# Re-timing the modulation steps across blocks and sharing the first block's high-part evacuation between the Scalar and Vector engines

A Trainium2 kernel in raw Bass, reviewed for correctness before it was run.

## The reference

~~~python
import numpy as np
import jax
import jax.numpy as jnp
def _softmax(x, axis=-1):
    return jax.nn.softmax(x, axis=axis)
def _gelu(x):
    return jax.nn.gelu(x, approximate=True)
def _silu(x):
    return jax.nn.silu(x)
def _sigmoid(x):
    return jax.nn.sigmoid(x)
def _layernorm(x, axis=-1, eps=1e-05):
    m = jnp.mean(x, axis=axis, keepdims=True)
    v = jnp.var(x, axis=axis, keepdims=True)
    return (x - m) / jnp.sqrt(v + eps)
def _scatter_add(tgt, idx, src, axis=0):
    return tgt.at[idx].add(src)
def _segment_sum(src, seg, n):
    return jax.ops.segment_sum(src, seg, n)
kernel_name = 'mk_adaln_ffn_d1_seqx_r4_ce48df'
def setup_inputs(seed: int=0):
    np.random.seed(seed)
    _w = jnp.asarray
    def _rec_inputs():
        import jax
        import jax.numpy as jnp
        _rk = jax.random.key(seed)
        x = -8.015e-05 + 0.9999 * jax.random.normal(jax.random.fold_in(_rk, 1), (64, 64, 512), jnp.float32)
        _lenS = 64 - jax.random.randint(jax.random.fold_in(_rk, 7), (64,), 0, max(1, 64 // 4) + 1, jnp.int32)
        _lenS2 = 64 - jax.random.randint(jax.random.fold_in(_rk, 8), (64,), 0, max(1, 64 // 4) + 1, jnp.int32)
        cond_1024 = 0.00191187 + 0.999416 * jax.random.normal(jax.random.fold_in(_rk, 11), (64, 256), jnp.float32)
        return (x, cond_1024)
    x, cond_1024 = _rec_inputs()
    def _L0_cond_setup():
        import jax, jax.numpy as jnp
        import numpy as np
        B, N, V_DIM, Q_DIM = (64, 100, 512, 256)
        key = jax.random.key(seed)
        k1, k2, k3, k4 = jax.random.split(key, 4)
        v = jax.random.normal(k1, (B, N, V_DIM), dtype=jnp.float32)
        q = jax.random.normal(k2, (B, Q_DIM), dtype=jnp.float32)
        W3 = jax.random.normal(k3, (Q_DIM, V_DIM), dtype=jnp.float32) * (1.0 / np.sqrt(Q_DIM))
        b3 = jnp.zeros((V_DIM,), dtype=jnp.float32)
        W2 = jax.random.normal(k4, (V_DIM, V_DIM), dtype=jnp.float32) * (1.0 / np.sqrt(V_DIM))
        b2 = jnp.zeros((V_DIM,), dtype=jnp.float32)
        return {'v': v, 'q': q, 'W3': W3, 'b3': b3, 'W2': W2, 'b2': b2}
    _L0_cond_all = _L0_cond_setup()
    _L0_cond_in = {k: v for k, v in _L0_cond_all.items() if k in ('W3', 'b3', 'W2', 'b2')}
    del _L0_cond_all
    def _L0_ffn_setup():
        import jax, jax.numpy as jnp
        import numpy as np
        BLOCK = 64
        def dequant4bit(q, scale):
            return (q.astype(jnp.float32) - 7.5) * jnp.repeat(scale, BLOCK, axis=1)
        key = jax.random.key(seed)
        ks = jax.random.split(key, 11)
        B, S, D, H, R = (4, 512, 512, 2048, 16)
        return {'x1': jax.random.normal(ks[0], (B, S, D), jnp.float32), 'w_up_q': jax.random.randint(ks[1], (H, D), 0, 16, dtype=jnp.int32), 'w_up_scale': jax.random.uniform(ks[2], (H, D // BLOCK), jnp.float32) * 0.02, 'b_up': jax.random.normal(ks[3], (H,), jnp.float32) * 0.01, 'w_up_lora_a': jax.random.normal(ks[4], (D, R), jnp.float32) * 0.02, 'w_up_lora_b': jax.random.normal(ks[5], (R, H), jnp.float32) * 0.02, 'w_down_q': jax.random.randint(ks[6], (D, H), 0, 16, dtype=jnp.int32), 'w_down_scale': jax.random.uniform(ks[7], (D, H // BLOCK), jnp.float32) * 0.02, 'b_down': jax.random.normal(ks[8], (D,), jnp.float32) * 0.01, 'w_down_lora_a': jax.random.normal(ks[9], (H, R), jnp.float32) * 0.02, 'w_down_lora_b': jax.random.normal(ks[10], (R, D), jnp.float32) * 0.02}
    _L0_ffn_all = _L0_ffn_setup()
    _L0_ffn_in = {k: v for k, v in _L0_ffn_all.items() if k in ('w_up_q', 'w_up_scale', 'b_up', 'w_up_lora_a', 'w_up_lora_b', 'w_down_q', 'w_down_scale', 'b_down', 'w_down_lora_a', 'w_down_lora_b')}
    del _L0_ffn_all
    return {'x': x, 'cond_1024': cond_1024, 'L0_cond_W3': _L0_cond_in['W3'], 'L0_cond_b3': _L0_cond_in['b3'], 'L0_cond_W2': _L0_cond_in['W2'], 'L0_cond_b2': _L0_cond_in['b2'], 'L0_ffn_w_up_q': _L0_ffn_in['w_up_q'], 'L0_ffn_w_up_scale': _L0_ffn_in['w_up_scale'], 'L0_ffn_b_up': _L0_ffn_in['b_up'], 'L0_ffn_w_up_lora_a': _L0_ffn_in['w_up_lora_a'], 'L0_ffn_w_up_lora_b': _L0_ffn_in['w_up_lora_b'], 'L0_ffn_w_down_q': _L0_ffn_in['w_down_q'], 'L0_ffn_w_down_scale': _L0_ffn_in['w_down_scale'], 'L0_ffn_b_down': _L0_ffn_in['b_down'], 'L0_ffn_w_down_lora_a': _L0_ffn_in['w_down_lora_a'], 'L0_ffn_w_down_lora_b': _L0_ffn_in['w_down_lora_b']}
def reference(x, cond_1024, L0_cond_W3, L0_cond_b3, L0_cond_W2, L0_cond_b2, L0_ffn_w_up_q, L0_ffn_w_up_scale, L0_ffn_b_up, L0_ffn_w_up_lora_a, L0_ffn_w_up_lora_b, L0_ffn_w_down_q, L0_ffn_w_down_scale, L0_ffn_b_down, L0_ffn_w_down_lora_a, L0_ffn_w_down_lora_b):
    import jax
    import jax.numpy as jnp
    def _L0_cond_ref(v, q, W3, b3, W2, b2):
        import jax, jax.numpy as jnp
        import numpy as np
        B, N, V_DIM, Q_DIM = (64, 100, 512, 256)
        q_emb = jax.nn.relu(q @ W3 + b3)
        n = v.shape[1]
        v_sum = jnp.sum(v, axis=1, keepdims=True)
        x = (n * v + v_sum) * q_emb[:, None, :]
        return jax.nn.relu(x @ W2 + b2)
    def _L0_ffn_ref(x1, w_up_q, w_up_scale, b_up, w_up_lora_a, w_up_lora_b, w_down_q, w_down_scale, b_down, w_down_lora_a, w_down_lora_b):
        import jax, jax.numpy as jnp
        import numpy as np
        BLOCK = 64
        def dequant4bit(q, scale):
            return (q.astype(jnp.float32) - 7.5) * jnp.repeat(scale, BLOCK, axis=1)
        w_up = dequant4bit(w_up_q, w_up_scale).T
        y1 = x1 @ w_up + b_up + x1 @ w_up_lora_a @ w_up_lora_b
        x2 = jax.nn.relu(y1)
        w_down = dequant4bit(w_down_q, w_down_scale).T
        y2 = x2 @ w_down + b_down + x2 @ w_down_lora_a @ w_down_lora_b
        return y2
    x = x + _L0_ffn_ref(_L0_cond_ref(x, cond_1024, L0_cond_W3, L0_cond_b3, L0_cond_W2, L0_cond_b2), L0_ffn_w_up_q, L0_ffn_w_up_scale, L0_ffn_b_up, L0_ffn_w_up_lora_a, L0_ffn_w_up_lora_b, L0_ffn_w_down_q, L0_ffn_w_down_scale, L0_ffn_b_down, L0_ffn_w_down_lora_a, L0_ffn_w_down_lora_b)
    return x
_drawn_inputs = setup_inputs
def setup_inputs(seed=0):
    import zlib
    import numpy as np
    out = dict(_drawn_inputs(seed))
    spreads = {'L0_cond_b3': (0.0, 0.1), 'L0_cond_b2': (0.0, 2.0)}
    factors = {'L0_ffn_b_up': 200.0, 'L0_ffn_b_down': 200.0}
    for name, (base, spread) in spreads.items():
        noise = np.random.default_rng([zlib.crc32(name.encode()), seed]).standard_normal(out[name].shape)
        drawn = base * np.exp(spread * noise) if base else spread * noise
        out[name] = jnp.asarray(drawn.astype(out[name].dtype))
    for name, factor in factors.items():
        out[name] = (out[name] * factor).astype(out[name].dtype)
    return out
~~~

## The kernel before

This version passed the check below.

~~~python
from contextlib import ExitStack
import concourse.bass as bass
from concourse import mybir
P = 128
QUAD = 32
BANK = 512
PARTS = 3
ALU = mybir.AluOpType
ACT = mybir.ActivationFunctionType
AXIS_X = mybir.AxisListType.X
F32 = mybir.dt.float32
F32R = mybir.dt.float32r
I32 = mybir.dt.int32
def adaln_ffn(nc, x, cond, w3, w2, biases, q_up, q_down, narrow, records, out):
    BLOCKS, _, KD, ROWS = x.shape
    KC, BATCH = cond.shape[1], cond.shape[2]
    D = KD * P
    NH = q_up.shape[1]
    SEQ = 64
    PER_BLOCK = ROWS // SEQ
    ZERO_POINT = 7.5
    X2_SLOTS, XM_SLOTS, FULL_SLOTS = 3, 2, 2
    LAG = 2
    HELD = NH - LAG
    EVACS = NH + KD
    GROUPS = [(0, 2), (2, 4), (4, 8), (8, 12), (12, NH)]
    ONE, PAIR, DOWN = range(3)
    pairs = [(PAIR, t, half) for t in range(2, NH, 2) for half in range(2)]
    downs = [(DOWN, t) for t in range(NH)]
    CHUNKS = [(ONE, 0), (ONE, 1)] + pairs[:2]
    for n in range(NH):
        CHUNKS += downs[n:n + 1] + pairs[n + 2:n + 3]
    UP_NEEDS = [1 + max(e for e, c in enumerate(CHUNKS) if c[0] != DOWN and c[1] == (t if t < 2 else t - t % 2))
                for t in range(NH)]
    DOWN_NEEDS = [1 + CHUNKS.index((DOWN, t)) for t in range(NH)]
    PRODUCTS = []
    for t in range(NH):
        PRODUCTS += [("up", t)] + [("down", t - LAG)] * (t >= LAG)
    AHEAD = 3
    MADE_AFTER = [[e for e in ([AHEAD + i] if i < 1 else [AHEAD + 1, AHEAD + 2] if i == 1 else [AHEAD + 1 + i])
                   if e < len(CHUNKS)] for i in range(len(PRODUCTS))]
    assert ROWS == BANK and BLOCKS >= 3 and KD == 4 and sum(map(len, MADE_AFTER)) == len(CHUNKS) - AHEAD
    SHIFT_AFTER = [("up", 4 + 2 * k) for k in range(KD)]
    MODULATE_AFTER = [("down", 4 + 2 * k - LAG) for k in range(KD)]
    SPLIT_AFTER = [("up", NH - 4 + k) for k in range(XM_SLOTS)]
    def records_needed(e):
        last = CHUNKS[e][1] + (CHUNKS[e][0] == PAIR)
        return next(g for g, (a, b) in enumerate(GROUPS) if a <= last < b) + 1
    with ExitStack() as ctx:
        base = (nc.sbuf_base + 63) // 64 * 64
        size = {}
        place = {}
        at = base
        for name, count in [
            ("w_up_hi", NH * D), ("w_up_lo", NH * D), ("w_down_hi", NH * D), ("w_down_lo", NH * D),
            ("w2_hi", KD * D), ("w2_lo", KD * D), ("x_in", KD * ROWS), ("res", KD * ROWS),
            ("xm_hi", XM_SLOTS * ROWS), ("xm_lo", XM_SLOTS * ROWS), ("x1_hi", KD * ROWS), ("x1_lo", KD * ROWS),
            ("x2_hi", X2_SLOTS * ROWS), ("x2_lo", X2_SLOTS * ROWS), ("full", FULL_SLOTS * ROWS),
            ("gate", KD * BATCH), ("sums", KD * PER_BLOCK), ("biases", biases.shape[1]), ("narrow", 3 * D),
        ]:
            place[name] = at
            at += (4 * count + 31) // 32 * 32
        ctx.enter_context(nc.sbuf_tensor("arena", [P, (at - nc.sbuf_base + 3) // 4 + 8], F32))
        def sb(name, shape, dt, over=None, skip=0):
            return nc.alloc_sbuf_tensor_at(name, shape, dt, offset=place[over or name] + skip)
        w_up_hi = sb("w_up_hi", [P, NH, KD, P], F32R)
        w_up_lo = sb("w_up_lo", [P, NH, KD, P], F32R)
        w_down_hi = sb("w_down_hi", [P, NH, D], F32R)
        w_down_lo = sb("w_down_lo", [P, NH, D], F32R)
        w2_hi = sb("w2_hi", [P, KD, D], F32R)
        w2_lo = sb("w2_lo", [P, KD, D], F32R)
        x_in = sb("x_in", [P, KD, ROWS], F32)
        res = sb("res", [P, KD, ROWS], F32)
        xm_hi = sb("xm_hi", [P, XM_SLOTS, ROWS], F32R)
        xm_lo = sb("xm_lo", [P, XM_SLOTS, ROWS], F32R)
        x1_hi = sb("x1_hi", [P, KD, ROWS], F32R)
        x1_lo = sb("x1_lo", [P, KD, ROWS], F32R)
        x2_hi = sb("x2_hi", [P, X2_SLOTS, ROWS], F32R)
        x2_lo = sb("x2_lo", [P, X2_SLOTS, ROWS], F32R)
        full = sb("full", [P, FULL_SLOTS, ROWS], F32)
        gate = sb("gate", [P, KD, BATCH], F32)
        sums = sb("sums", [P, KD, PER_BLOCK], F32)
        bias = sb("biases", [P, biases.shape[1]], F32)
        b_up, b_down = bias[:, 0:NH], bias[:, NH:NH + KD]
        b2, b3 = bias[:, NH + KD:NH + 2 * KD], bias[:, NH + 2 * KD:NH + 3 * KD]
        narrow_r = sb("narrow", [P, 3, D], F32R)
        lora_up, scale_down, lora_down = narrow_r[:, 0, :], narrow_r[:, 1, :], narrow_r[:, 2, :]
        codes_up = sb("codes_up", [P, NH, D], I32, over="w_up_lo")
        codes_down = sb("codes_down", [P, NH, D], I32, over="w_down_lo")
        REC = 3 * P
        REC_SKIP = 4 * NH * (D - REC)
        raw_narrow = sb("raw_narrow", [P, 4, D], F32, over="w_up_hi")
        raw_records = sb("raw_records", [P, NH, REC], F32, over="w_up_hi", skip=REC_SKIP)
        record = sb("record", [P, NH, REC], F32R, over="w_down_hi", skip=REC_SKIP)
        raw_w2 = sb("raw_w2", [P, KD, D], F32, over="w_down_hi")
        assert 4 * 4 * D <= REC_SKIP
        weight = sb("weight", [P, 2, D], F32, over="res")
        expand_up = sb("expand_up", [P, D], F32R, over="res", skip=2 * 4 * D)
        raw_w3 = sb("raw_w3", [P, KC, D], F32, over="x2_hi")
        raw_cond = sb("raw_cond", [P, KC, BATCH], F32, over="x2_lo")
        acc = [ctx.enter_context(nc.psum_tensor(f"acc{m}", [P, BANK], F32)) for m in range(KD)]
        up_ps = [ctx.enter_context(nc.psum_tensor(f"up_ps{m}", [P, BANK], F32)) for m in range(2)]
        scale_ps = ctx.enter_context(nc.psum_tensor("scale_ps", [P, BANK], F32))
        lora_ps = ctx.enter_context(nc.psum_tensor("lora_ps", [P, BANK], F32))
        w2_ps = [up_ps[0], up_ps[1], scale_ps, lora_ps]
        def sem(name):
            return ctx.enter_context(nc.semaphore(name))
        cond_loaded, bias_loaded, narrow_loaded = sem("cond_loaded"), sem("bias_loaded"), sem("narrow_loaded")
        w2_loaded = [sem(f"w2_loaded{k}") for k in range(KD)]
        record_loaded = [sem(f"record_loaded{g}") for g in range(len(GROUPS))]
        codes_loaded = [sem(f"codes_loaded{g}") for g in range(len(GROUPS))]
        x_loaded = [sem(f"x_loaded{k}") for k in range(KD)]
        res_loaded, out_stored = sem("res_loaded"), sem("out_stored")
        w2_cast, w2_split = sem("w2_cast"), sem("w2_split")
        narrow_cast, lora_up_split, lora_down_split, scale_down_split = (
            sem("narrow_cast"), sem("lora_up_split"), sem("lora_down_split"), sem("scale_down_split"))
        record_cast, record_split = sem("record_cast"), sem("record_split")
        gate_ready, gate_done = sem("gate_ready"), sem("gate_done")
        table_loaded = sem("table_loaded")
        scale_ready, lora_ready = sem("scale_ready"), sem("lora_ready")
        dequant_done, weight_full, weight_hi, weight_ready = (
            sem("dequant_done"), sem("weight_full"), sem("weight_hi"), sem("weight_ready"))
        summed, shifted, modulated = sem("summed"), sem("shifted"), sem("modulated")
        xm_hi_done, xm_split = sem("xm_hi_done"), sem("xm_split")
        w2_step_done = sem("w2_step_done")
        product_ready, relu_done, act_hi_done, act_split = (
            sem("product_ready"), sem("relu_done"), sem("act_hi_done"), sem("act_split"))
        down_done = sem("down_done")
        acc_done, out_ready = sem("acc_done"), sem("out_ready")
        def before(block):
            return KD + EVACS * block
        codes_up4 = codes_up[:].rearrange("p t (k h) -> p t k h", h=P)
        def part_of(e, up_weights, down_weights):
            form, t = CHUNKS[e][:2]
            if form == DOWN:
                return down_weights[:, t, :]
            if form == ONE:
                return up_weights[:, t].rearrange("p k h -> p (k h)")
            half = CHUNKS[e][2]
            return up_weights[:, t:t + 2, 2 * half:2 * half + 2, :].rearrange("p t k h -> p t (k h)")
        def like(e, bank):
            return bank[:].rearrange("p (t c) -> p t c", t=2) if CHUNKS[e][0] == PAIR else bank[:]
        def scratch(e):
            return like(e, weight[:, e % 2, :])
        block = ctx.enter_context(nc.Block())
        @block.sync
        def _(sp):
            def load_x(b):
                for k in range(KD):
                    sp.dma_start(x_in[:, k, :], x[b, :, k, :]).then_inc(x_loaded[k], 16)
            def load_res(b):
                sp.dma_start(res[:], x[b]).then_inc(res_loaded, 16)
            def store(b):
                for m in range(KD):
                    sp.wait_ge(out_ready, b * KD + m + 1)
                    sp.dma_start(out[b, :, m, :], res[:, m, :]).then_inc(out_stored, 16)
            def load_group(g):
                a, b = GROUPS[g]
                sp.dma_start(raw_records[:, a:b, :], records[:, a:b, :]).then_inc(record_loaded[g], 16)
            def load_codes(g):
                a, b = GROUPS[g]
                sp.dma_start(codes_up[:, a:b, :], q_up[:, a:b, :]).then_inc(codes_loaded[g], 16)
                sp.dma_start(codes_down[:, a:b, :], q_down[:, a:b, :]).then_inc(codes_loaded[g], 16)
            sp.dma_start(raw_w3[:], w3[:]).then_inc(cond_loaded, 16)
            for k in range(KD):
                sp.dma_start(x_in[:, k, :], x[0, :, k, :]).then_inc(x_loaded[k], 16)
                if k < KD - 1:
                    sp.dma_start(raw_w2[:, k, :], w2[:, k, :]).then_inc(w2_loaded[k], 16)
            sp.dma_start(raw_narrow[:], narrow[:]).then_inc(narrow_loaded, 16)
            load_group(0)
            sp.dma_start(raw_w2[:, KD - 1, :], w2[:, KD - 1, :]).then_inc(w2_loaded[KD - 1], 16)
            load_codes(0)
            for g in range(1, len(GROUPS)):
                load_group(g)
                load_codes(g)
            sp.wait_ge(xm_split, KD)
            load_x(1)
            sp.wait_ge(weight_ready, len(CHUNKS))
            load_res(0)
            store(0)
            with sp.Fori(1, BLOCKS - 1) as b:
                sp.wait_ge(xm_split, b * KD + KD)
                load_x(b + 1)
                sp.wait_ge(out_stored, b * (16 * KD))
                load_res(b)
                store(b)
            sp.wait_ge(out_stored, (BLOCKS - 1) * (16 * KD))
            load_res(BLOCKS - 1)
            store(BLOCKS - 1)
            sp.wait_ge(out_stored, BLOCKS * 16 * KD)
        @block.scalar
        def _(act):
            def relu_tile(source, bias_col, n, slot, hi):
                whole = full[:, slot % FULL_SLOTS, :]
                act.wait_ge(product_ready, n + 1)
                if not (isinstance(n, int) and n < FULL_SLOTS):
                    act.wait_ge(act_split, n - FULL_SLOTS + 1)
                act.activation(whole, source, ACT.Relu, bias=bias_col).then_inc(relu_done, 1)
                act.wait_ge(relu_done, n + 1)
                act.copy(hi, whole).then_inc(act_hi_done, 1)
            def weight_high(e):
                act.wait_ge(weight_full, e + 1)
                act.copy(part_of(e, w_up_hi, w_down_hi), scratch(e)).then_inc(weight_hi, 1)
            def cast_records(g):
                a, b = GROUPS[g]
                act.wait_ge(record_loaded[g], 16)
                act.copy(record[:, a:b, :], raw_records[:, a:b, :]).then_inc(record_cast, 1)
            act.dma_start(bias[:], biases[:]).then_inc(bias_loaded, 16)
            act.dma_start(raw_cond[:], cond[:]).then_inc(cond_loaded, 16)
            act.wait_ge(bias_loaded, 16)
            act.activation(sums[:, 0, 0:KD], b3, ACT.Relu).then_inc(table_loaded, 1)
            act.wait_ge(gate_ready, 1)
            act.activation(gate[:, 0, :], w2_ps[0][:, 0:BATCH], ACT.Relu, bias=b3[:, 0:1]).then_inc(gate_done, 1)
            for k in range(KD):
                if k > 0:
                    act.wait_ge(gate_ready, k + 1)
                    act.activation(gate[:, k, :], w2_ps[k][:, 0:BATCH], ACT.Relu, bias=b3[:, k:k + 1]).then_inc(gate_done, 1)
                if k < KD - 1:
                    act.wait_ge(w2_loaded[k], 16)
                    act.copy(w2_hi[:, k, :], raw_w2[:, k, :]).then_inc(w2_cast, 1)
            act.wait_ge(narrow_loaded, 16)
            act.copy(expand_up[:], raw_narrow[:, 0, :]).then_inc(narrow_cast, 1)
            act.copy(lora_up, raw_narrow[:, 1, :]).then_inc(narrow_cast, 1)
            cast_records(0)
            act.wait_ge(w2_loaded[KD - 1], 16)
            act.copy(w2_hi[:, KD - 1, :], raw_w2[:, KD - 1, :]).then_inc(w2_cast, 1)
            act.copy(narrow_r[:, 1:3, :], raw_narrow[:, 2:4, :]).then_inc(narrow_cast, 1)
            cast_records(1)
            weight_high(0)
            for m in range(KD):
                relu_tile(acc[m][:], b2[:, m:m + 1], m, m, x1_hi[:, m, :])
            cast_records(2)
            weight_high(1)
            weight_high(2)
            def body(b, first, last):
                for i, (kind, j) in enumerate(PRODUCTS):
                    if kind == "up":
                        if j >= X2_SLOTS:
                            act.wait_ge(down_done, b * (NH - 1) + (j - X2_SLOTS + 1))
                        relu_tile(up_ps[j % 2][:], b_up[:, j:j + 1], b * EVACS + (KD + j), j, x2_hi[:, j % X2_SLOTS, :])
                    if first:
                        for e in MADE_AFTER[i]:
                            weight_high(e)
                        if i in (2, 4):
                            cast_records(2 + i // 2)
                if not last:
                    for m in range(KD):
                        relu_tile(w2_ps[m][:], b2[:, m:m + 1], b * EVACS + (KD + NH + m), m, x1_hi[:, m, :])
            body(0, True, False)
            with act.Fori(1, BLOCKS - 1) as b:
                body(b, False, False)
            body(BLOCKS - 1, False, True)
        @block.gpsimd
        def _(pool):
            def low_of_w2(k):
                pool.wait_ge(w2_cast, k + 1)
                pool.tensor_tensor(w2_lo[:, k, :], raw_w2[:, k, :], w2_hi[:, k, :].bitcast(F32),
                                   ALU.subtract).then_inc(w2_split, 1)
            def low_of_records(g):
                a, b = GROUPS[g]
                dest = record[2 * QUAD:P, a:b, P:REC]
                pool.wait_ge(record_cast, g + 1)
                pool.tensor_tensor(dest, raw_records[2 * QUAD:P, a:b, P:REC], dest.bitcast(F32),
                                   ALU.subtract).then_inc(record_split, 1)
            for k in range(KD - 1):
                low_of_w2(k)
            pool.wait_ge(w2_split, KD - 1)
            low_of_records(0)
            pool.wait_ge(record_split, 1)
            low_of_w2(KD - 1)
            pool.wait_ge(w2_split, KD)
            pool.wait_ge(narrow_cast, 3)
            pool.tensor_tensor(scale_down[2 * QUAD:P, :], raw_narrow[2 * QUAD:P, 2, :],
                               scale_down[2 * QUAD:P, :].bitcast(F32), ALU.subtract).then_inc(scale_down_split, 1)
            pool.wait_ge(scale_down_split, 1)
            for n, q in enumerate((1, 3)):
                rows = slice(q * QUAD, (q + 1) * QUAD)
                pool.tensor_tensor(lora_down[rows, :], raw_narrow[rows, 3, :], lora_down[rows, :].bitcast(F32),
                                   ALU.subtract).then_inc(lora_down_split, 1)
                pool.wait_ge(lora_down_split, n + 1)
            for g in range(1, len(GROUPS)):
                low_of_records(g)
        @block.vector
        def _(dve):
            def batches(k):
                return x_in[:, k, :].rearrange("p (b n) -> p b n", n=SEQ)
            def shift(k, b):
                dve.wait_ge(x_loaded[k], b * 16 + 16)
                dve.tensor_reduce(sums[:, k, :], batches(k), AXIS_X, ALU.add).then_inc(summed, 1)
                dve.wait_ge(summed, b * KD + (k + 1))
                dve.scalar_tensor_tensor(out=batches(k), in0=batches(k), scalar=float(SEQ),
                                         in1=sums[:, k, :].unsqueeze(2).to_broadcast([P, PER_BLOCK, SEQ]),
                                         op0=ALU.mult, op1=ALU.add).then_inc(shifted, 1)
            def modulate(k, b):
                dve.wait_ge(shifted, b * KD + (k + 1))
                if isinstance(b, int) and b == 0:
                    dve.wait_ge(gate_done, k + 1)
                g = gate[:, k, bass.ds(b * PER_BLOCK, PER_BLOCK)]
                dve.tensor_tensor(batches(k), batches(k), g.unsqueeze(2).to_broadcast([P, PER_BLOCK, SEQ]),
                                  ALU.mult).then_inc(modulated, 1)
            def split_xm(k, b):
                s = k % XM_SLOTS
                dve.wait_ge(modulated, b * KD + (k + 1))
                if k >= XM_SLOTS:
                    dve.wait_ge(w2_step_done, b * (KD - XM_SLOTS) + (k - XM_SLOTS + 1))
                dve.tensor_copy(xm_hi[:, s, :], x_in[:, k, :]).then_inc(xm_hi_done, 1)
                dve.wait_ge(xm_hi_done, b * KD + (k + 1))
                dve.tensor_tensor(xm_lo[:, s, :], x_in[:, k, :], xm_hi[:, s, :].bitcast(F32),
                                  ALU.subtract).then_inc(xm_split, 1)
            def low_of_act(hi, lo, n, slot):
                dve.wait_ge(act_hi_done, n + 1)
                dve.tensor_tensor(lo, full[:, slot % FULL_SLOTS, :], hi.bitcast(F32), ALU.subtract).then_inc(act_split, 1)
            def dequantize(e):
                group = records_needed(e) - 1
                if e == 0 or group != records_needed(e - 1) - 1:
                    dve.wait_ge(codes_loaded[group], 32)
                dve.wait_ge(scale_ready, e + 1)
                if e >= 2:
                    dve.wait_ge(weight_ready, e - 1)
                dve.scalar_tensor_tensor(out=scratch(e), in0=part_of(e, codes_up4, codes_down), scalar=-ZERO_POINT,
                                         in1=like(e, scale_ps), op0=ALU.add, op1=ALU.mult).then_inc(dequant_done, 1)
                dve.wait_ge(dequant_done, e + 1)
                dve.wait_ge(lora_ready, e + 1)
                dve.tensor_tensor(scratch(e), scratch(e), like(e, lora_ps), ALU.add).then_inc(weight_full, 1)
            def weight_low(e):
                dve.wait_ge(weight_hi, e + 1)
                dve.tensor_tensor(part_of(e, w_up_lo, w_down_lo), scratch(e),
                                  part_of(e, w_up_hi, w_down_hi).bitcast(F32), ALU.subtract).then_inc(weight_ready, 1)
            dve.wait_ge(table_loaded, 1)
            for k in range(KD):
                if k == KD - 1:
                    dve.wait_ge(narrow_cast, 2)
                    for q in (1, 3):
                        rows = slice(q * QUAD, (q + 1) * QUAD)
                        dve.tensor_tensor(lora_up[rows, :], raw_narrow[rows, 1, :], lora_up[rows, :].bitcast(F32),
                                          ALU.subtract).then_inc(lora_up_split, 1)
                shift(k, 0)
                modulate(k, 0)
                split_xm(k, 0)
            dequantize(0)
            for m in range(KD):
                low_of_act(x1_hi[:, m, :], x1_lo[:, m, :], m, m)
                if m == 0:
                    weight_low(0)
                if m == 1:
                    dequantize(1)
            weight_low(1)
            dequantize(2)
            weight_low(2)
            def body(b, first, last):
                for i, (kind, j) in enumerate(PRODUCTS):
                    made = MADE_AFTER[i] if first else []
                    for e in made:
                        dequantize(e)
                        if e != made[-1]:
                            weight_low(e)
                    if kind == "up":
                        s = j % X2_SLOTS
                        low_of_act(x2_hi[:, s, :], x2_lo[:, s, :], b * EVACS + (KD + j), j)
                    for e in made[-1:]:
                        weight_low(e)
                    if not last and (kind, j) in SHIFT_AFTER:
                        shift(SHIFT_AFTER.index((kind, j)), b + 1)
                    if not last and (kind, j) in MODULATE_AFTER:
                        modulate(MODULATE_AFTER.index((kind, j)), b + 1)
                    if not last and (kind, j) in SPLIT_AFTER:
                        split_xm(SPLIT_AFTER.index((kind, j)), b + 1)
                if not last:
                    for k in range(XM_SLOTS, KD):
                        split_xm(k, b + 1)
                    for m in range(KD):
                        low_of_act(x1_hi[:, m, :], x1_lo[:, m, :], b * EVACS + (KD + NH + m), m)
                dve.wait_ge(res_loaded, b * 16 + 16)
                for m in range(KD):
                    dve.wait_ge(acc_done, b * KD + (m + 1))
                    dve.scalar_tensor_tensor(out=res[:, m, :], in0=acc[m][:], scalar=b_down[:, m:m + 1],
                                             in1=res[:, m, :], op0=ALU.add, op1=ALU.add).then_inc(out_ready, 1)
            body(0, True, False)
            with dve.Fori(1, BLOCKS - 1) as b:
                body(b, False, False)
            body(BLOCKS - 1, False, True)
        @block.tensor
        def _(pe):
            def three_passes(dest, w_hi, w_lo, a_hi, a_lo, start, stop):
                pe.matmul(dest, w_hi, a_hi, start=start, stop=False)
                pe.matmul(dest, w_hi, a_lo, start=False, stop=False)
                return pe.matmul(dest, w_lo, a_hi, start=False, stop=stop)
            def w2_step(k, b, banks):
                s = k % XM_SLOTS
                pe.wait_ge(xm_split, b * KD + (k + 1))
                for m in range(KD):
                    cols = slice(m * P, (m + 1) * P)
                    mm = three_passes(banks[m][:], w2_hi[:, k, cols], w2_lo[:, k, cols], xm_hi[:, s, :], xm_lo[:, s, :],
                                      k == 0, k == KD - 1)
                    if k == KD - 1:
                        mm.then_inc(product_ready, 1)
                if k < KD - XM_SLOTS:
                    mm.then_inc(w2_step_done, 1)
            def expand(e):
                form, t = CHUNKS[e][:2]
                if e == 0 or records_needed(e) > records_needed(e - 1):
                    pe.wait_ge(record_split, records_needed(e))
                if CHUNKS[e] == (DOWN, 0):
                    pe.wait_ge(scale_down_split, 1)
                    pe.wait_ge(lora_down_split, 2)
                count = 1 + (form == PAIR)
                rows = record[:, t, 0:P]
                scale_up, wide = (record[:, t:t + count, i * P:(i + 1) * P] for i in (1, 2))
                for bank, still, moving, still_down, moving_down, freed, made in (
                        (scale_ps, expand_up, scale_up, rows, scale_down, dequant_done, scale_ready),
                        (lora_ps, lora_up, wide, record[:, t, 2 * P:3 * P], lora_down, weight_full, lora_ready)):
                    if e >= 1:
                        pe.wait_ge(freed, e)
                    if form == DOWN:
                        mm = pe.matmul(bank[:], still_down, moving_down, start=True, stop=True)
                    else:
                        ks = range(KD) if form == ONE else range(2 * CHUNKS[e][2], 2 * CHUNKS[e][2] + 2)
                        dest = bank[:].rearrange("p (t k h) -> p t k h", t=count, h=P)
                        for n, k in enumerate(ks):
                            mm = pe.matmul(dest[:, :, n, :], still[:, k * P:(k + 1) * P], moving, start=True, stop=True)
                    mm.then_inc(made, 1)
            def up(j, b, first):
                if j == 0:
                    pe.wait_ge(act_split, b * EVACS + KD)
                if j >= 2:
                    pe.wait_ge(relu_done, b * EVACS + (KD + j - 1))
                if first:
                    pe.wait_ge(weight_ready, UP_NEEDS[j])
                for k in range(KD):
                    mm = three_passes(up_ps[j % 2][:], w_up_hi[:, j, k, :], w_up_lo[:, j, k, :],
                                      x1_hi[:, k, :], x1_lo[:, k, :], k == 0, k == KD - 1)
                mm.then_inc(product_ready, 1)
            def down(j, b, first):
                s = j % X2_SLOTS
                pe.wait_ge(act_split, b * EVACS + (KD + j + 1))
                if first:
                    pe.wait_ge(weight_ready, DOWN_NEEDS[j])
                for m in range(KD):
                    if j == 0 and not first:
                        pe.wait_ge(out_ready, b * KD + (m + 1 - KD))
                    cols = slice(m * P, (m + 1) * P)
                    mm = three_passes(acc[m][:], w_down_hi[:, j, cols], w_down_lo[:, j, cols],
                                      x2_hi[:, s, :], x2_lo[:, s, :], j == 0, j == NH - 1)
                    if j == NH - 1:
                        mm.then_inc(acc_done, 1)
                if j < NH - 1:
                    mm.then_inc(down_done, 1)
            def body(b, first, last):
                for i, (kind, j) in enumerate(PRODUCTS):
                    (up if kind == "up" else down)(j, b, first)
                    for e in MADE_AFTER[i] if first else []:
                        expand(e)
                if not last:
                    pe.wait_ge(relu_done, b * EVACS + (KD + NH))
                    for k in range(KD):
                        w2_step(k, b + 1, w2_ps)
                for j in range(HELD, NH):
                    down(j, b, first)
            pe.wait_ge(cond_loaded, 32)
            for m in range(KD):
                for k in range(KC):
                    mm = pe.matmul(w2_ps[m][:, 0:BATCH], raw_w3[:, k, m * P:(m + 1) * P], raw_cond[:, k, :],
                                   start=(k == 0), stop=(k == KC - 1))
                mm.then_inc(gate_ready, 1)
            for k in range(KD):
                pe.wait_ge(w2_split, k + 1)
                w2_step(k, 0, acc)
                if k == KD - 2:
                    pe.wait_ge(gate_done, KD)
                    pe.wait_ge(lora_up_split, 2)
                    expand(0)
            expand(1)
            expand(2)
            body(0, True, False)
            with pe.Fori(1, BLOCKS - 1) as b:
                body(b, False, False)
            body(BLOCKS - 1, False, True)
def kernel(**inputs):
    import numpy as np
    import concourse.bacc as bacc
    from concourse.bass_utils import run_bass_kernel_spmd
    a = {k.replace("L0_", ""): np.asarray(v) for k, v in inputs.items()}
    batch, seq, d = a["x"].shape
    hidden = a["ffn_w_up_q"].shape[0]
    kd, nh, nk = d // P, hidden // P, a["cond_W3"].shape[0] // P
    blocks = batch * seq // BANK
    rank = a["ffn_w_up_lora_a"].shape[1]
    group = hidden // a["ffn_w_down_scale"].shape[1]
    def tiles(w):
        return w.reshape(-1, P, w.shape[1]).transpose(1, 0, 2)
    def column(b):
        return b.reshape(-1, P).T
    def by_quadrant(w, quadrants, first):
        out = np.zeros((P, w.shape[1]), np.float32)
        for q in quadrants:
            out[q * QUAD + first:q * QUAD + first + w.shape[0]] = w
        return out
    every, high_low = range(4), (0, 2)
    feature_group = np.arange(hidden) // group
    expander = by_quadrant((np.arange(QUAD)[:, None] == feature_group[None, :]).astype(np.float32), high_low, 0)
    scale_up = by_quadrant(a["ffn_w_up_scale"].T, high_low, 0)
    wide = by_quadrant(a["ffn_w_up_lora_b"], every, 0)
    for q in every:
        wide[q * QUAD + rank:q * QUAD + 2 * rank] = a["ffn_w_down_lora_a"].T
    records = np.stack([w.reshape(P, nh, P) for w in (expander, scale_up, wide)], 2).reshape(P, nh, 3 * P)
    narrow = np.stack([expander[:, :d], by_quadrant(a["ffn_w_up_lora_a"].T, every, 0),
                       by_quadrant(a["ffn_w_down_scale"].T, high_low, 0),
                       by_quadrant(a["ffn_w_down_lora_b"], every, rank)], 1)
    arrays = {
        "x": a["x"].reshape(blocks, BANK, kd, P).transpose(0, 3, 2, 1),
        "cond": tiles(a["cond_1024"].T),
        "w3": tiles(a["cond_W3"]),
        "w2": tiles(a["cond_W2"]),
        "biases": np.concatenate([column(a[n]) for n in ("ffn_b_up", "ffn_b_down", "cond_b2", "cond_b3")], 1),
        "q_up": a["ffn_w_up_q"].reshape(nh, P, kd, P).transpose(3, 0, 2, 1).reshape(P, nh, d),
        "q_down": a["ffn_w_down_q"].reshape(d, nh, P).transpose(2, 1, 0),
        "narrow": narrow,
        "records": records,
    }
    nc = bacc.Bacc("TRN2", target_bir_lowering=False, num_devices=1)
    sent, args = {}, []
    for name, value in arrays.items():
        value = np.ascontiguousarray(value)
        sent[f"in_{name}"] = value
        args.append(nc.dram_tensor(f"in_{name}", value.shape, mybir.dt.from_np(value.dtype), kind="ExternalInput").ap())
    shape = (blocks, P, kd, BANK)
    args.append(nc.dram_tensor("out", shape, F32, kind="ExternalOutput").ap())
    adaln_ffn(nc, *args)
    got = run_bass_kernel_spmd(nc, [sent], core_ids=[0]).results[0]["out"]
    return np.ascontiguousarray(got.reshape(shape).transpose(0, 3, 2, 1)).reshape(batch, seq, d)
~~~

## The change

The change shortens the start of the kernel and evens out the Vector engine's work inside each block. In the first block, the fp32r high parts of the odd x1 tiles are made by the Vector engine instead of the Scalar engine, and the first weight chunk's high copy moves behind the first relu. The sum, shift, modulate and split steps for the next block get separate places in the product schedule. The first x load and the cond load are also issued earlier, ahead of the w3 load and the bias load on their queues.

~~~diff
--- before.py
+++ after.py
@@ -39,11 +39,12 @@
     AHEAD = 3
     MADE_AFTER = [[e for e in ([AHEAD + i] if i < 1 else [AHEAD + 1, AHEAD + 2] if i == 1 else [AHEAD + 1 + i])
                    if e < len(CHUNKS)] for i in range(len(PRODUCTS))]
     assert ROWS == BANK and BLOCKS >= 3 and KD == 4 and sum(map(len, MADE_AFTER)) == len(CHUNKS) - AHEAD
-    SHIFT_AFTER = [("up", 4 + 2 * k) for k in range(KD)]
-    MODULATE_AFTER = [("down", 4 + 2 * k - LAG) for k in range(KD)]
-    SPLIT_AFTER = [("up", NH - 4 + k) for k in range(XM_SLOTS)]
+    SUM_AFTER = [("up", 4 + 2 * k) for k in range(KD)]
+    SHIFT_AFTER = [("down", 4 + 2 * k - LAG) for k in range(KD)]
+    MODULATE_AFTER = [("up", 5 + 2 * k) for k in range(KD)]
+    SPLIT_AFTER = [("up", NH - XM_SLOTS + k) for k in range(XM_SLOTS)]
     def records_needed(e):
         last = CHUNKS[e][1] + (CHUNKS[e][0] == PAIR)
         return next(g for g, (a, b) in enumerate(GROUPS) if a <= last < b) + 1
     with ExitStack() as ctx:
@@ -160,11 +161,12 @@
             def load_codes(g):
                 a, b = GROUPS[g]
                 sp.dma_start(codes_up[:, a:b, :], q_up[:, a:b, :]).then_inc(codes_loaded[g], 16)
                 sp.dma_start(codes_down[:, a:b, :], q_down[:, a:b, :]).then_inc(codes_loaded[g], 16)
-            sp.dma_start(raw_w3[:], w3[:]).then_inc(cond_loaded, 16)
             for k in range(KD):
                 sp.dma_start(x_in[:, k, :], x[0, :, k, :]).then_inc(x_loaded[k], 16)
+                if k == 0:
+                    sp.dma_start(raw_w3[:], w3[:]).then_inc(cond_loaded, 16)
                 if k < KD - 1:
                     sp.dma_start(raw_w2[:, k, :], w2[:, k, :]).then_inc(w2_loaded[k], 16)
             sp.dma_start(raw_narrow[:], narrow[:]).then_inc(narrow_loaded, 16)
             load_group(0)
@@ -195,19 +197,20 @@
                 act.wait_ge(product_ready, n + 1)
                 if not (isinstance(n, int) and n < FULL_SLOTS):
                     act.wait_ge(act_split, n - FULL_SLOTS + 1)
                 act.activation(whole, source, ACT.Relu, bias=bias_col).then_inc(relu_done, 1)
-                act.wait_ge(relu_done, n + 1)
-                act.copy(hi, whole).then_inc(act_hi_done, 1)
+                if hi is not None:
+                    act.wait_ge(relu_done, n + 1)
+                    act.copy(hi, whole).then_inc(act_hi_done, 1)
             def weight_high(e):
                 act.wait_ge(weight_full, e + 1)
                 act.copy(part_of(e, w_up_hi, w_down_hi), scratch(e)).then_inc(weight_hi, 1)
             def cast_records(g):
                 a, b = GROUPS[g]
                 act.wait_ge(record_loaded[g], 16)
                 act.copy(record[:, a:b, :], raw_records[:, a:b, :]).then_inc(record_cast, 1)
+            act.dma_start(raw_cond[:], cond[:]).then_inc(cond_loaded, 16)
             act.dma_start(bias[:], biases[:]).then_inc(bias_loaded, 16)
-            act.dma_start(raw_cond[:], cond[:]).then_inc(cond_loaded, 16)
             act.wait_ge(bias_loaded, 16)
             act.activation(sums[:, 0, 0:KD], b3, ACT.Relu).then_inc(table_loaded, 1)
             act.wait_ge(gate_ready, 1)
             act.activation(gate[:, 0, :], w2_ps[0][:, 0:BATCH], ACT.Relu, bias=b3[:, 0:1]).then_inc(gate_done, 1)
@@ -225,11 +228,12 @@
             act.wait_ge(w2_loaded[KD - 1], 16)
             act.copy(w2_hi[:, KD - 1, :], raw_w2[:, KD - 1, :]).then_inc(w2_cast, 1)
             act.copy(narrow_r[:, 1:3, :], raw_narrow[:, 2:4, :]).then_inc(narrow_cast, 1)
             cast_records(1)
-            weight_high(0)
             for m in range(KD):
-                relu_tile(acc[m][:], b2[:, m:m + 1], m, m, x1_hi[:, m, :])
+                relu_tile(acc[m][:], b2[:, m:m + 1], m, m, x1_hi[:, m, :] if m % 2 == 0 else None)
+                if m == 0:
+                    weight_high(0)
             cast_records(2)
             weight_high(1)
             weight_high(2)
             def body(b, first, last):
@@ -283,11 +287,12 @@
         @block.vector
         def _(dve):
             def batches(k):
                 return x_in[:, k, :].rearrange("p (b n) -> p b n", n=SEQ)
-            def shift(k, b):
+            def sum_up(k, b):
                 dve.wait_ge(x_loaded[k], b * 16 + 16)
                 dve.tensor_reduce(sums[:, k, :], batches(k), AXIS_X, ALU.add).then_inc(summed, 1)
+            def shift(k, b):
                 dve.wait_ge(summed, b * KD + (k + 1))
                 dve.scalar_tensor_tensor(out=batches(k), in0=batches(k), scalar=float(SEQ),
                                          in1=sums[:, k, :].unsqueeze(2).to_broadcast([P, PER_BLOCK, SEQ]),
                                          op0=ALU.mult, op1=ALU.add).then_inc(shifted, 1)
@@ -333,18 +338,22 @@
                     for q in (1, 3):
                         rows = slice(q * QUAD, (q + 1) * QUAD)
                         dve.tensor_tensor(lora_up[rows, :], raw_narrow[rows, 1, :], lora_up[rows, :].bitcast(F32),
                                           ALU.subtract).then_inc(lora_up_split, 1)
+                sum_up(k, 0)
                 shift(k, 0)
                 modulate(k, 0)
                 split_xm(k, 0)
             dequantize(0)
             for m in range(KD):
+                if m % 2 == 1:
+                    dve.wait_ge(relu_done, m + 1)
+                    dve.wait_ge(act_hi_done, m)
+                    dve.tensor_copy(x1_hi[:, m, :], full[:, m % FULL_SLOTS, :]).then_inc(act_hi_done, 1)
                 low_of_act(x1_hi[:, m, :], x1_lo[:, m, :], m, m)
                 if m == 0:
                     weight_low(0)
-                if m == 1:
-                    dequantize(1)
+            dequantize(1)
             weight_low(1)
             dequantize(2)
             weight_low(2)
             def body(b, first, last):
@@ -358,8 +367,10 @@
                         s = j % X2_SLOTS
                         low_of_act(x2_hi[:, s, :], x2_lo[:, s, :], b * EVACS + (KD + j), j)
                     for e in made[-1:]:
                         weight_low(e)
+                    if not last and (kind, j) in SUM_AFTER:
+                        sum_up(SUM_AFTER.index((kind, j)), b + 1)
                     if not last and (kind, j) in SHIFT_AFTER:
                         shift(SHIFT_AFTER.index((kind, j)), b + 1)
                     if not last and (kind, j) in MODULATE_AFTER:
                         modulate(MODULATE_AFTER.index((kind, j)), b + 1)
~~~

## The check

The check is the build for the chip, then a run in the instruction-level simulator with its race detector on. The run must end, and the outputs must be finite and agree with the reference within bounds. The ways it can end:

A. it passes
B. a data race: two accesses to the same memory (SBUF, PSUM or DRAM) that nothing orders, a PSUM bank conflict among them
C. a semaphore race: a wait that different increments can meet, or an increment or clear that is not ordered with a wait and can change what the wait sees
D. deadlock or hang: instructions wait on each other for ever, whether the build finds the cycle, the simulator stops, or the run times out
E. NaN or inf turns up in an output or on the way
F. wrong values: finite, but they differ from the reference by more than the check allows
G. a read of memory that was never written or still holds another tile's data, or an access out of bounds
H. the build refuses the kernel: no space, an operand or instruction that the hardware rules do not allow, or a check of the builder such as low-precision accumulation
I. the chip stops the program with an error

## The review, before the run

**Re-timed modulation.** Per feature tile the order is still sum, shift, modulate, split. For k=0 these come after up4, down2, up5 and up14; for k=3, sum, shift and modulate come after up10, down8 and up11. Every key exists in `PRODUCTS`: ups run 0..15 and downs 0..13. `shift` keeps `dve.wait_ge(summed, b * KD + (k + 1))`, and `modulate` still waits on `shifted`. Counts are four per block on one engine. Safe.

**xm slots.** The splits of k=0,1 move from up12/13 to up14/15, which is later. The previous block's reads of those slots finished before its `product_ready`, which the Vector engine has already seen through `act_hi_done`. k=2,3 still wait on `w2_step_done`. Safe.

**x_in reload.** `sp.wait_ge(xm_split, b * KD + KD)` still guards `load_x(b + 1)`. Safe.

**DMA order.** `cond_loaded` is waited at 32, which needs both loads. `bias_loaded` is a separate semaphore. Safe.

**Deadlock.** `weight_high(0)` needs `dequantize(0)`, which precedes the Vector loop. `dequantize(1)` now follows that loop and needs only `expand(1)`, whose bank waits are `dequant_done` and `weight_full` at 1. The Scalar engine reaches `weight_high(1)` after all four relus, which need `act_split` of at most 2. No cycle.

**full slots.** Relu 3 rewrites slot 1 after `act_split >= 2`, so it follows the Vector copy and subtraction of tile 1, provided the tile 1 subtraction was itself properly ordered.

**Numerics.** `tensor_copy` into an F32R tile is already how `xm_hi` is made. No change in precision.

**act_hi_done: the least trusted place.** Before the change only the Scalar engine incremented it, in order, so value n+1 meant tile n. In the first block the increments now come from Scalar (tile 0), Vector (tile 1), Scalar (tile 2) and Vector (tile 3).

`dve.wait_ge(act_hi_done, m)` orders the Vector increment after the preceding Scalar one. The following Scalar increment also has to come after the Vector one, and nothing makes it.

- Scalar tile 2 waits for `product_ready >= 3`. It also waits on `act.wait_ge(act_split, n - FULL_SLOTS + 1)`, which is `act_split >= 1`.
- `act_split` reaches 1 when the Vector engine finishes `low_of_act` of tile 0. That is before `weight_low(0)` and before the tile 1 `tensor_copy`.
- Scalar can then run relu 2 and `act.copy(hi, whole).then_inc(act_hi_done, 1)` while the Vector copy of tile 1 has not completed.

`low_of_act` for tile 1 waits for `act_hi_done >= 2`. Tile 0 plus tile 1 gives 2, but tile 0 plus tile 2 also gives 2. The second combination would let the subtraction read `x1_hi[:, 1, :]` while the copy that writes it is in flight on the same engine. Program order does not close this: the Trainium skill's VectorE page says the drain between Vector operations does not make a same-engine read-after-write safe.

With likely timings the Vector copy finishes first. Relu 2 and its copy are two Scalar operations, against one short Vector copy after `weight_low(0)`. Values would probably be right, but the order rests on timing. A detector that asks which increments can meet a wait should report this one.

Tile 3 is sound. Its wait at 3 needs all three earlier increments. The next Scalar increment is tile n=4, behind `up(0)`, which waits for `act_split >= KD`. Tile 2's wait at 3 also needs all three.

A separate semaphore for the Vector copies would close the gap. So would making Scalar tile 2 wait for `act_split >= 2`.

Chances: A 14%, B 8%, C 72%, D 2%, E 0.5%, F 1.5%, G 0.5%, H 1%, I 0.5%.

Forecast: C

## The result

The version failed with a semaphore race.

~~~text
SemaphoreRace: Activation (I-242) increments semaphore 148:act_hi_done from 2 to 3 and is not ordered after DVE (I-810)'s wait for it >= 2, which can be met by DVE (I-808) (incremented it to 2) and also by this update: on hardware the wait may pass after either.
~~~

## The repair

A later version passed the same check. Against the failing version:

~~~diff
--- before.py
+++ after.py
@@ -124,12 +124,11 @@
         summed, shifted, modulated = sem("summed"), sem("shifted"), sem("modulated")
         xm_hi_done, xm_split = sem("xm_hi_done"), sem("xm_split")
         w2_step_done = sem("w2_step_done")
-        product_ready, relu_done, act_hi_done, act_split = (
-            sem("product_ready"), sem("relu_done"), sem("act_hi_done"), sem("act_split"))
+        product_ready, relu_done, act_split = sem("product_ready"), sem("relu_done"), sem("act_split")
+        act_hi_done = sem("act_hi_done")
+        x1_even_hi, x1_odd_hi = sem("x1_even_hi"), sem("x1_odd_hi")
         down_done = sem("down_done")
         acc_done, out_ready = sem("acc_done"), sem("out_ready")
-        def before(block):
-            return KD + EVACS * block
         codes_up4 = codes_up[:].rearrange("p t (k h) -> p t k h", h=P)
         def part_of(e, up_weights, down_weights):
             form, t = CHUNKS[e][:2]
@@ -192,7 +191,7 @@
             sp.wait_ge(out_stored, BLOCKS * 16 * KD)
         @block.scalar
         def _(act):
-            def relu_tile(source, bias_col, n, slot, hi):
+            def relu_tile(source, bias_col, n, slot, hi, hi_done=act_hi_done):
                 whole = full[:, slot % FULL_SLOTS, :]
                 act.wait_ge(product_ready, n + 1)
                 if not (isinstance(n, int) and n < FULL_SLOTS):
@@ -200,7 +199,7 @@
                 act.activation(whole, source, ACT.Relu, bias=bias_col).then_inc(relu_done, 1)
                 if hi is not None:
                     act.wait_ge(relu_done, n + 1)
-                    act.copy(hi, whole).then_inc(act_hi_done, 1)
+                    act.copy(hi, whole).then_inc(hi_done, 1)
             def weight_high(e):
                 act.wait_ge(weight_full, e + 1)
                 act.copy(part_of(e, w_up_hi, w_down_hi), scratch(e)).then_inc(weight_hi, 1)
@@ -230,7 +229,7 @@
             act.copy(narrow_r[:, 1:3, :], raw_narrow[:, 2:4, :]).then_inc(narrow_cast, 1)
             cast_records(1)
             for m in range(KD):
-                relu_tile(acc[m][:], b2[:, m:m + 1], m, m, x1_hi[:, m, :] if m % 2 == 0 else None)
+                relu_tile(acc[m][:], b2[:, m:m + 1], m, m, x1_hi[:, m, :] if m % 2 == 0 else None, x1_even_hi)
                 if m == 0:
                     weight_high(0)
             cast_records(2)
@@ -312,8 +311,8 @@
                 dve.wait_ge(xm_hi_done, b * KD + (k + 1))
                 dve.tensor_tensor(xm_lo[:, s, :], x_in[:, k, :], xm_hi[:, s, :].bitcast(F32),
                                   ALU.subtract).then_inc(xm_split, 1)
-            def low_of_act(hi, lo, n, slot):
-                dve.wait_ge(act_hi_done, n + 1)
+            def low_of_act(hi, lo, n, slot, hi_done=act_hi_done, before=KD):
+                dve.wait_ge(hi_done, n - before + 1)
                 dve.tensor_tensor(lo, full[:, slot % FULL_SLOTS, :], hi.bitcast(F32), ALU.subtract).then_inc(act_split, 1)
             def dequantize(e):
                 group = records_needed(e) - 1
@@ -347,9 +346,8 @@
             for m in range(KD):
                 if m % 2 == 1:
                     dve.wait_ge(relu_done, m + 1)
-                    dve.wait_ge(act_hi_done, m)
-                    dve.tensor_copy(x1_hi[:, m, :], full[:, m % FULL_SLOTS, :]).then_inc(act_hi_done, 1)
-                low_of_act(x1_hi[:, m, :], x1_lo[:, m, :], m, m)
+                    dve.tensor_copy(x1_hi[:, m, :], full[:, m % FULL_SLOTS, :]).then_inc(x1_odd_hi, 1)
+                low_of_act(x1_hi[:, m, :], x1_lo[:, m, :], m, m, (x1_even_hi, x1_odd_hi)[m % 2], m - m // 2)
                 if m == 0:
                     weight_low(0)
             dequantize(1)
~~~

## Which parts matter

Each of these was run through the same check:

- only the part of the repair at lines 127 to 132 (from `product_ready, relu_done, act_hi_done, act_split = (`) of the failing version: failed with a semaphore race, as before
- only the part of the repair at lines 195 to 195 (from `def relu_tile(source, bias_col, n, slot, hi):`) of the failing version: failed with a semaphore race, as before
- only the part of the repair at lines 315 to 316 (from `def low_of_act(hi, lo, n, slot):`) of the failing version: was refused by the build ("ValueError: I-803: sem-ge-imm wait on semaphore #148 (act_hi_done) compares with -3, which the hardware reads as unsigned 4294967293. A wait value must be between 0 and 2147483647. /   line 540, in kernel: got = run_bass_kernel_spmd(nc, [sent], core_ids=[0]).results[0]["out"]")
- the repair without its part at lines 203 to 203 (from `act.copy(hi, whole).then_inc(act_hi_done, 1)`) of the failing version: deadlocked ("DeadlockException: Deadlock detected! / simulate(): machine quiescent with 26 timeline(s) still parked — deadlock: /   core 0 I-112: parked on SemWait { wait: SyncWait { sync_type: semaphore, id: 139, ant_name: Some("weight_ready"), wait_mode: sem_ge_imm, wait_value: Some(32), wait_reg: None }, receive_overhead_ns: 0 }")
- the repair without its part at lines 233 to 233 (from `relu_tile(acc[m][:], b2[:, m:m + 1], m, m, x1_hi[:, m, :] if m % 2 == `) of the failing version: deadlocked ("DeadlockException: Deadlock detected! / simulate(): machine quiescent with 26 timeline(s) still parked — deadlock: /   core 0 I-112: parked on SemWait { wait: SyncWait { sync_type: semaphore, id: 139, ant_name: Some("weight_ready"), wait_mode: sem_ge_imm, wait_value: Some(32), wait_reg: None }, receive_overhead_ns: 0 }")
- the repair without its part at lines 350 to 352 (from `dve.wait_ge(act_hi_done, m)`) of the failing version: was refused by the build ("ValueError: I-803: sem-ge-imm wait on semaphore #149 (act_hi_done) compares with -3, which the hardware reads as unsigned 4294967293. A wait value must be between 0 and 2147483647. /   line 539, in kernel: got = run_bass_kernel_spmd(nc, [sent], core_ids=[0]).results[0]["out"]")

## Why

**The fault.** The failing version counts two engines' work on one semaphore. For the four x1 tiles of the first block, the Scalar engine makes the high parts of tiles 0 and 2 with `act.copy(hi, whole).then_inc(act_hi_done, 1)`. The Vector engine makes those of tiles 1 and 3 with `dve.tensor_copy(...).then_inc(act_hi_done, 1)`.

Right after the tile 1 copy, `low_of_act` runs `dve.wait_ge(act_hi_done, n + 1)`, a wait for 2. Tile 0 plus tile 1 makes 2, but so does tile 0 plus tile 2.

What holds back Scalar tile 2 is too weak. It waits for `product_ready` at 3 and, through `act.wait_ge(act_split, n - FULL_SLOTS + 1)`, for `act_split` at 1. The Vector engine raises `act_split` to 1 at the tile 0 subtraction. That stands before `weight_low(0)`, the tile 1 copy and the tile 1 wait. Scalar's tile 2 increment is therefore unordered with that wait.

**The message.** Counted in the simulated order, tile 0 takes the semaphore to 1 and the Vector copy of tile 1 takes it to 2 (DVE I-808). The Scalar copy of tile 2 then takes it from 2 to 3 (Activation I-242). DVE I-810's wait for 2 is the one in `low_of_act` for tile 1. In this run the intended increment arrived first; the tool objects that the other one could have met the wait too.

`dve.wait_ge(act_hi_done, m)` orders each Vector increment after the Scalar one before it. It does nothing for the Scalar increment that follows.

**The repair.** It gives each producer its own semaphore: `x1_even_hi` for Scalar tiles 0 and 2, and `x1_odd_hi` for Vector tiles 1 and 3. With `before` equal to `m - m // 2`, the four waits become even 1, odd 1, even 2, odd 2. Only the tile 1 copy can now meet the tile 1 wait, so this is a cure and does not merely silence the check. `act_hi_done` now starts at tile n = KD, hence `n - before + 1` with `before=KD`, and only Scalar increments it.

**What the part runs show.** The parts work as a set.
- The declarations alone, or the new `relu_tile` signature alone, still race, because no increment or wait moves.
- The new `low_of_act` alone is refused: tile 0 waits for 0 - 4 + 1 = -3. Leaving out lines 350 to 352 gives the same -3.
- Leaving out line 203 or line 233 deadlocks. The Vector loop's first `low_of_act` waits on `x1_even_hi`, and it stands before `weight_low(0)`. Scalar's tile 0 copy increments `act_hi_done` instead, so nothing ever raises `x1_even_hi`. `weight_ready` then stays at 0, and the sync engine, later in its own code, is parked at `sp.wait_ge(weight_ready, len(CHUNKS))`, which is 32.

The outer helper `def before(block)` is called nowhere in the failing version, so deleting it has no bearing. Dropping `dve.wait_ge(act_hi_done, m)` follows from the split; the tile 1 copy's input is still guarded by `relu_done`.

**Not settled.** No run shows whether the failing version's output values were right. Making Scalar tile 2 wait for `act_split` at 2 should also order the increment after the wait; not run. The re-timed sum, shift, modulate and split steps and the reordered loads are unchanged by the repair, and the repaired version passed.

## On a chip

It could do harm: if Scalar's tile 2 increment met the wait, the subtraction could read `x1_hi[:, 1, :]` while the Vector copy into it was still finishing. The Trainium skill's VectorE page reports that a dependent read with no semaphore, directly after its writer on the same Vector engine, returned stale data on trn2. Whether real timing ever lets tile 2 get there first is not shown; in the simulated run it did not.

## The review in hindsight

The forecast was right, and for the reason the tool printed. The deciding step was to list the increments of `act_hi_done` by engine and ask which sets reach 2: "Tile 0 plus tile 1 gives 2, but tile 0 plus tile 2 also gives 2." The review then worked out Scalar tile 2's own wait on the Vector engine, `act_split >= 1`, and placed the increment that meets it before the tile 1 copy.

It also saw that `dve.wait_ge(act_hi_done, m)` orders only one direction. It did not let the likely timing talk it out of the race: "Values would probably be right, but the order rests on timing." The message agrees, since in the run the Vector increment came first.

Its first suggested fix, a separate semaphore for the Vector copies, is the form the repair took. The part runs add that, in the form this repair took, the Scalar increments and the wait counts had to move with it. Its second suggestion, a stronger `act_split` wait, has not been run. No real flaw shows in the reasoning.

## What to carry to other kernels

When part of a job moves to another engine, check every semaphore that counted the job: a value that named one tile while a single engine incremented it may now be reached by a different set of increments. For each wait, list all increments that could bring the count there, and find what holds back each one that should come later; a wait that orders one producer after the other does not order the reverse. Giving each producer its own semaphore cured it in this kernel, but the increments, the waits and the count offsets must change together, since parts of such a split raced, deadlocked or gave a negative wait value.
